# A change to a kernel

A Trainium2 kernel in raw Bass. Each change is traced through the code before it is run; then its result is given, and at the end why.

## The inputs

The reference program's inputs, by name, type and shape:

~~~text
x: float32 [100000, 128]
src: int32 [25000]
dst: int32 [25000]
L0_gnn_theta_w: float32 [128, 128]
L0_gnn_phi_w: float32 [128, 128]
L0_gnn_fc1_w: float32 [128, 128]
L0_gnn_bn0_g: float32 [128]
L0_gnn_bn0_b: float32 [128]
L0_gnn_bn1_g: float32 [128]
L0_gnn_bn1_b: float32 [128]
L1_gnn_W1l: float32 [128, 128]
L1_gnn_b1l: float32 [128]
L1_gnn_W1r: float32 [128, 128]
L1_gnn_W2l: float32 [128, 128]
L1_gnn_b2l: float32 [128]
L1_gnn_W2r: float32 [128, 128]
~~~

## The kernel

This version passes the check below. Parts that the changes do not touch are left out, as marked.

~~~python
import concourse.bass as bass
from concourse import mybir
from contextlib import ExitStack
def gnn_program(nc, x, src, dst, theta_w, phi_w, fc1_w, bn0_g, bn0_b, bn1_g, bn1_b,
                w1l, b1, w1r, w2l, b2, w2r, out):
    f32, i32, bf16, u8 = mybir.dt.float32, mybir.dt.int32, mybir.dt.bfloat16, mybir.dt.uint8
    ALU, ACT, AX = mybir.AluOpType, mybir.ActivationFunctionType, mybir.AxisListType
    P = 128
    N, C = x.shape
    E = src.shape[0]
    EPS = 1e-5
    T = 4
    CH = T * P
    CHUNKS = -(-E // CH)
    EP = CHUNKS * CH
    TILES = EP // P
    LASTN = E - (CHUNKS - 1) * CH
    B = 2
    Q = TILES // B
    G = 8
    UN = G * P
    UNITS = -(-N // UN)
# ... lines 23 to 25 left out
    assert E % P and CHUNKS % 2 == 1 and TILES == B * Q and Q <= P and N % PZ == 0 and UNITS == 2 * CHUNKS
# ... lines 27 to 32 left out
    xs_spill = scratch("xs_spill", [CHUNKS, P, CH], f32)
    xd_spill = scratch("xd_spill", [CHUNKS, P, CH], f32)
    mean0_tab = scratch("mean0_tab", [Z + EP, C], f32)
    t1_tab = scratch("t1_tab", [Z + EP, C], f32)
    base2 = scratch("base2", [CHUNKS, P, CH], f32)
    ctx = ExitStack()
    with ctx:
# ... lines 40 to 47 left out
        edge_cols = sb("edge_cols", [P, EP])
        same = sb("same", [P, EP], u8)
        ident = sb("ident", [P, P])
        centre = sb("centre", [P, P])
        w_in = sb("w_in", [P, 7, P])
        thT, phT, fcT = (sb(n, [P, P]) for n in ("thT", "phT", "fcT"))
        w1lT, w1rT, w2lT, w2rT = (sb(n, [P, P]) for n in ("w1lT", "w1rT", "w2lT", "w2rT"))
# ... lines 55 to 60 left out
        b2_rows = sb("b2_rows", [P, CH], bf16)
        ones_bf = sb("ones_bf", [P, P], bf16)
# ... lines 63 to 75 left out
        yT = sb("yT", [P, UN])
        hT = sb("hT", [P, UN])
        sq = sb("sq", [P, UN])
        ob = sb("ob", [P, 2, UN])
        bn = sb("bn", [P, G, 6])
        small = sb("small", [P, 8, G])
        g1 = sb("g1", [P, 2, 2 * CH])
        dx = sb("dx", [P, CH])
        dT = sb("dT", [P, 2, CH])
        bnE = sb("bnE", [P, CHUNKS, 6])
        mvE = sb("mvE", [P, 8])
        rl = sb("rl", [P, 2, CH])
        sc = sb("sc", [P, 2, CH])
        tr = sb("tr", [P, 2, CH])
        PA = pb("PA", [P, UN])
        PC = pb("PC", [P, UN])
        PE_ = [pb(f"PE{k}", [P, CH]) for k in range(4)]
        def ge(e, s, v):
            if not (isinstance(v, int) and v <= 0):
                e.wait_ge(s, v)
# ... lines 96 to 98 left out
        def steps(e, first, last, body, head=2, tail=0):
            i = first
            while i < last and (i < first + head or i % 2):
                body(i, i // 2, i % 2)
                i += 1
            stop = max(i // 2, (last - tail) // 2)
            if stop > i // 2:
                with e.Fori(i // 2, stop) as j:
                    body(j * 2, j, 0)
                    body(j * 2 + 1, j, 1)
            for i in range(2 * stop if stop > i // 2 else i, last):
                body(i, i // 2, i % 2)
        def prev(i, j, p):
# ... lines 112 to 117 stand in the diff
            return ap.rearrange("p (t c) -> p t c", t=n)
        def cols(i):
            return bass.ds(i * CH, CH)
        s_apart = sem("waited")
        s_par, s_tlay, s_w = sem("params_loaded"), sem("targets_loaded"), sem("weights_loaded")
        s_pad, s_pads = sem("pad_tiles_set"), sem("padded_rows_written")
        s_zero, s_same, s_sameb = sem("tables_zeroed"), sem("same_row_written"), sem("same_loaded")
        s_id, s_cst = sem("identity_built"), sem("constants_set")
        s_row, s_dv, s_rowT, s_carry, s_carryT = (sem(n) for n in (
            "row_ready", "dve_setup", "row_transposed", "carry_ready", "carry_transposed"))
        s_lay, s_layT, s_idx = sem("layout_ready"), sem("layout_transposed"), sem("indices_ready")
        s_wc, s_wT, s_wR, s_b2 = (sem(n) for n in ("weights_centred", "weights_transposed", "weights_ready", "b2_ready"))
        b_x, b_st = sems("unit_loaded"), sems("unit_stored")
        b_z, b_bn, b_q = sem("z_ready"), sem("unit_stats"), sem("unit_stats_sum")
        b_var, b_std, b_r, b_y = (sem(n) for n in ("var_ready", "std_ready", "rstd_ready", "y_ready"))
        b_T, b_yT, b_w1, b_h, b_w2 = (sem(n) for n in ("y_transposed", "yT_ready", "w1_done", "h_ready", "w2_done"))
        b_sq, b_red, b_std2, b_r2, b_out = (sem(n) for n in ("squares_ready", "squares_summed", "std2_ready", "rstd2_ready", "unit_out"))
        p_idx = sem("indices_staged")
        e_g, e_sp = sems("x_rows_gathered"), sems("x_rows_spilled")
        e_dd, e_T, e_ev, e_mm, e_c, e_bn = (sem(n) for n in (
            "difference_ready", "rows_transposed", "columns_ready", "edge_product", "edge_copied", "edge_stats"))
# ... lines 139 to 147 left out
        l_T, l_ev, l_sc, l_t, l_tu, l_h, l_hr, l_w2, l_b = (sem("l_" + n) for n in (
# ... lines 149 to 155 left out
        rl_i = sq[:, :]
        def lay_i(k):
            return tiles(ob[:, k // 2, (k % 2) * HALF:(k % 2) * HALF + B * P].bitcast(i32), B)[0:Q]
        def lay(k):
            t = (xb[:, 0], xb[:, 1], yb, yT, hT)[k // 4] if k >= 8 else xb[:, k // 4]
            return tiles(t[:, (k % 4) * B * P:(k % 4) * B * P + B * P], B)[0:Q]
        START, S_, EIDX, SCAN, CNT, INV, ENDF, DM, DSC, XDI, SRCF, ONE = range(12)
        SAME8 = tiles(dT[:, 0, 0:B * P // 4].bitcast(u8), B)[0:Q]
        carry = sc[0:1, 0, 0:TILES + 1]
        row_ps = PE_[0][0:1, 0:TILES]
        carry_ps = PE_[1][0:Q, 0:B]
        lay_ps = PA
        block = ctx.enter_context(nc.Block())
        def unit_rows(t, u):
            at = N - UN if isinstance(u, int) and u == UNITS - 1 else u * UN
            return t[bass.ds(at, UN), :].rearrange("(p g) c -> p (g c)", p=P)
        def chunk_rows(tab, i):
            return tab[bass.ds(i * CH + Z, CH), :].rearrange("(t p) c -> p t c", p=P)
        @block.sync
        def _(sp):
# ... lines 176 to 178 left out
            sp.dma_start(dst_pad[bass.ds(1, E)], dst).then_inc(s_pads, 16)
            sp.dma_start(src_pad[bass.ds(0, E)], src).then_inc(s_pads, 16)
            sp.dma_start(dst_pad[bass.ds(0, 1)].rearrange("(a n) -> a n", a=1), idx_stage[0:1, 0, 0:1]).then_inc(s_pads, 16)
            sp.dma_start(dst_pad[bass.ds(1 + E, EP + 1 - E)].rearrange("(a n) -> a n", a=1),
                         pos_idx[0:1, 0:EP + 1 - E]).then_inc(s_pads, 16)
            sp.dma_start(src_pad[bass.ds(E, EP - E)].rearrange("(a n) -> a n", a=1),
                         row_of[0:1, 0:EP - E]).then_inc(s_pads, 16)
            sp.wait_ge(s_pads, 80)
            for k in range(3):
                sp.dma_start(lay_i(k), dst_pad[bass.ds(k, EP)].rearrange("(b q n) -> q b n", b=B, q=Q)).then_inc(s_tlay, 16)
# ... lines 189 to 191 left out
            sp.dma_start(b2_all[:, :], b2.rearrange("(a n) -> a n", a=1).to_broadcast([P, C])).then_inc(s_par, 16)
# ... lines 193 to 196 left out
            sp.dma_start(position.rearrange("(p n) a -> p (n a)", p=PZ),
                         edge_cols[0:PZ, 0:N // PZ].bitcast(i32)).then_inc(s_zero, 16)
            sp.dma_start(mean0_tab[0:Z, :], edge_cols[:, 0:C]).then_inc(s_zero, 16)
            sp.dma_start(t1_tab[0:Z, :], edge_cols[:, 0:C]).then_inc(s_zero, 16)
            sp.wait_ge(s_idx, 1)
            def load_unit(u, j, p):
                ge(sp, b_y, u - 1)
                sp.dma_start(xb[:, p, :], unit_rows(x, u)).then_inc(b_x[p], 16)
            def store_unit(u, j, p):
                ge(sp, b_out, u + 1)
                if isinstance(u, int) and u == UNITS - 1:
                    sp.wait_ge(b_st[1 - p], 16 * (j + 1))
                sp.dma_start(unit_rows(out, u), ob[:, p, :]).then_inc(b_st[p], 16)
            load_unit(0, 0, 0)
            def edge1(i, j, p):
                load_unit(*following(i, j, p))
                sp.wait_ge(e_g[p], 128 * (j + 1))
                sp.dma_start(xs_spill[i] if isinstance(i, int) else xs_spill[bass.ds(i, 1)].rearrange("a p n -> (a p) n"),
                             g1[:, p, 0:CH]).then_inc(e_sp[p], 16)
                sp.dma_start(xd_spill[i] if isinstance(i, int) else xd_spill[bass.ds(i, 1)].rearrange("a p n -> (a p) n"),
                             g1[:, p, CH:2 * CH]).then_inc(e_sp[p], 16)
                if isinstance(i, int) and i == 0:
                    return
                store_unit(*prev(i, j, p))
            steps(sp, 0, CHUNKS, edge1)
            def store_mean0(i, j, p):
                sp.wait_ge(k_m, i + 1)
                sp.dma_start(chunk_rows(mean0_tab, i), tiles(tr[:, p, :], T)).then_inc(k_st[p], 16)
            steps(sp, 0, CHUNKS, store_mean0)
            def dense(u, j, p):
                if not (isinstance(u, int) and u == UNITS - 1):
                    load_unit(*following(u, j, p))
                store_unit(*prev(u, j, p))
            steps(sp, CHUNKS, UNITS, dense, tail=2)
            store_unit(UNITS - 1, (UNITS - 1) // 2, (UNITS - 1) % 2)
            sp.wait_ge(k_st[0], 16 * ((CHUNKS + 1) // 2))
            sp.wait_ge(k_st[1], 16 * (CHUNKS // 2))
            sp.wait_ge(e_sp[0], 32 * ((CHUNKS + 1) // 2))
            sp.wait_ge(e_sp[1], 32 * (CHUNKS // 2))
            sp.wait_ge(b_y, UNITS)
            def at(t, i):
                return t[i] if isinstance(i, int) else t[bass.ds(i, 1)].rearrange("a p n -> (a p) n")
            def load5(i, j, p):
                ge(sp, l_x, i - 1)
# ... lines 241 to 259 stand in the diff
            def load6(i, j, p):
                ge(sp, o_z, i - 1)
                sp.dma_start(xb[:, p, 0:CH], at(base2, i)).then_inc(o_b[p], 16)
            steps(sp, 0, CHUNKS, load6)
        @block.gpsimd
        def _(gp):
            gp.memset(ident[:, :], 0.0).then_inc(s_id, 1)
            gp.wait_ge(s_id, 1)
            gp.affine_select(out=ident[:, :], in_=ident[:, :], compare_op=ALU.not_equal, fill=1.0,
                             base=0, pattern=[[-1, P]], channel_multiplier=1).then_inc(s_id, 1)
            gp.iota(lay(EIDX), [[Q * P, B], [1, P]], base=0, channel_multiplier=P,
                    allow_small_or_imprecise_dtypes=True).then_inc(s_id, 1)
# ... lines 272 to 276 left out
            def rows(i, j, p):
# ... lines 278 to 280 left out
                gp.tensor_copy(idx_stage[:, p, :], gather1[:, i, :] if isinstance(i, int)
                               else gather1[:, bass.ds(i, 1), :].rearrange("p a n -> p (a n)")).then_inc(p_idx, 1)
                wait_apart(gp, p_idx, i + 1)
                for t in range(2 * T):
                    gp.indirect_dma_start(g1[:, p, t * C:(t + 1) * C], None, x,
                                          bass.IndirectOffsetOnAxis(ap=idx_stage[:, p, t:t + 1], axis=0)).then_inc(e_g[p], 16)
            steps(gp, 0, CHUNKS, rows)
            gp.wait_ge(s_zero, 48)
            P1 = CHUNKS
            def set_pos(i, j, p):
                ge(gp, q_set[p], 64 * j)
                gp.tensor_copy(idx_stage[:, p, 0:T], scat_idx[:, bass.ds(i * T, T)]).then_inc(p_idx, 1)
                gp.tensor_copy(val_stage[:, p, :], row_of[:, bass.ds(i * T, T)]).then_inc(p_idx, 1)
                wait_apart(gp, p_idx, P1 + 2 * i + 2)
                for t in range(T):
                    gp.indirect_dma_start(position, bass.IndirectOffsetOnAxis(ap=idx_stage[:, p, t:t + 1], axis=0),
# ... lines 297 to 299 left out
            steps(gp, 0, CHUNKS, set_pos)
# ... lines 301 to 303 left out
            def mask_pos(i, j, p):
# ... lines 305 to 307 left out
                gp.tensor_copy(pos_idx[:, bass.ds(i * T, T)], max_stage[:, p, :]).then_inc(q_max, 1)
            def get_pos(i, j, p):
                ge(gp, q_max, 2 * i - 2)
                gp.tensor_copy(idx_stage[:, p, 0:T], gather1[:, i, 0:T] if isinstance(i, int)
                               else gather1[:, bass.ds(i, 1), 0:T].rearrange("p a n -> p (a n)")).then_inc(p_idx, 1)
                wait_apart(gp, p_idx, P2 + i + 1)
                for t in range(T):
                    gp.indirect_dma_start(got_stage[:, p, t:t + 1], None, position,
                                          bass.IndirectOffsetOnAxis(ap=idx_stage[:, p, t:t + 1], axis=0)).then_inc(q_get[p], 16)
                if not (isinstance(i, int) and i == 0):
                    mask_pos(*prev(i, j, p))
            steps(gp, 0, CHUNKS, get_pos)
# ... lines 320 to 323 left out
            gp.wait_ge(b_st[0], 16 * (UNITS // 2))
            gp.wait_ge(b_st[1], 16 * (UNITS // 2))
            P3 = 4 * CHUNKS
            def gather5(i, j, p):
                ge(gp, l_x, i - 1)
                gp.tensor_copy(idx_stage[:, p, 0:T], pos_idx[:, bass.ds(i * T, T)]).then_inc(p_idx, 1)
                wait_apart(gp, p_idx, P3 + i + 1)
                for t in range(T):
                    gp.indirect_dma_start(ob[:, p, t * C:(t + 1) * C], None, mean0_tab,
                                          bass.IndirectOffsetOnAxis(ap=idx_stage[:, p, t:t + 1], axis=0)).then_inc(l_g[p], 16)
            steps(gp, 0, CHUNKS, gather5)
# ... lines 335 to 337 left out
            def gather6(i, j, p):
                ge(gp, o_h, i - 1)
                gp.tensor_copy(idx_stage[:, p, 0:T], pos_idx[:, bass.ds(i * T, T)]).then_inc(p_idx, 1)
                if isinstance(i, int) and i < 2:
# ... lines 342 to 344 left out
                for t in range(T):
                    gp.indirect_dma_start(g1[:, p, t * C:(t + 1) * C], None, t1_tab,
                                          bass.IndirectOffsetOnAxis(ap=idx_stage[:, p, t:t + 1], axis=0)).then_inc(o_g[p], 16)
            def scatter6(i, j, p):
                ge(gp, o_st[p], 64 * j)
                gp.wait_ge(o_out, i + 1)
                gp.tensor_copy(idx_stage[:, p, T:2 * T], scat_idx[:, bass.ds(i * T, T)]).then_inc(p_idx, 1)
                wait_apart(gp, p_idx, P4 + 2 * CHUNKS - 1 + i - (CHUNKS - 2) if isinstance(i, int) and i >= CHUNKS - 2 else P4 + 2 * i + 4)
                for t in range(T):
                    gp.indirect_dma_start(out, bass.IndirectOffsetOnAxis(ap=idx_stage[:, p, T + t:T + t + 1], axis=0),
                                          ob[:, p, t * C:(t + 1) * C], None, bounds_check=N - 1, oob_is_err=False).then_inc(o_st[p], 16)
            gather6(0, 0, 0)
            gather6(1, 0, 1)
            def turn6(i, j, p):
                gather6(i, j, p)
                scatter6(i - 2, j - 1, p)
            steps(gp, 2, CHUNKS, turn6, head=0)
            scatter6(CHUNKS - 2, (CHUNKS - 2) // 2, (CHUNKS - 2) % 2)
            scatter6(CHUNKS - 1, (CHUNKS - 1) // 2, (CHUNKS - 1) % 2)
            gp.wait_ge(o_st[0], 64 * ((CHUNKS + 1) // 2))
            gp.wait_ge(o_st[1], 64 * (CHUNKS // 2))
            gp.wait_ge(s_zero, 48)
        @block.scalar
# ... lines 368 to 396 stand in the diff
            act.activation(thT[:, :], PE_[2][:, 0:P], ACT.Copy).then_inc(s_wR, 1)
            act.activation(phT[:, :], PE_[2][:, P:2 * P], ACT.Copy).then_inc(s_wR, 1)
            act.activation(fcT[:, :], PE_[2][:, 2 * P:3 * P], ACT.Copy).then_inc(s_wR, 1)
            act.activation(w1lT[:, :], PE_[2][:, 3 * P:4 * P], ACT.Copy).then_inc(s_wR, 1)
            act.activation(w1rT[:, :], PE_[3][:, 0:P], ACT.Copy).then_inc(s_wR, 1)
            act.wait_ge(s_par, 96)
# ... lines 403 to 417 stand in the diff
            def edge2(i, j, p):
                ge(act, f_mm, i - 1)
                act.activation(rl[:, p, :], edge_cols[:, cols(i)], ACT.Relu, bias=mvE[:, 4:5], scale=mvE[:, 3:4]).then_inc(f_r, 1)
            steps(act, 0, CHUNKS, edge2)
            act.wait_ge(m_aff, 4)
            act.activation(mvE[:, 2:3], mvE[:, 1:2], ACT.Sqrt, bias=eps[:, 0:1]).then_inc(m_st, 1)
            act.wait_ge(m_aff, 6)
            def edge3(i, j, p):
                ge(act, k_sc, i - 1)
# ... lines 427 to 438 stand in the diff
                act.wait_ge(l_w2, i + 1)
                ge(act, l_bst[p], 16 * j)
                act.activation(rl[:, p, :], PE_[2][:, :], ACT.Copy).then_inc(l_b, 1)
            def edge5(i, j, p):
                act.wait_ge(l_var, i + 1)
                root(small[:, 3, :], small[:, 2, :], 1.0 / C, EPS).then_inc(l_std, 1)
                act.wait_ge(l_T, 2 * i + 1)
                act.activation(edge_cols[:, cols(i)], half(PA, 0), ACT.Copy).then_inc(l_ev, 1)
                act.wait_ge(l_T, 2 * i + 2)
                ge(act, l_w2, i - 1)
                act.activation(half(yT, p), half(PA, 1), ACT.Copy).then_inc(l_ev, 1)
                if not (isinstance(i, int) and i == 0):
                    h5(*prev(i, j, p))
            steps(act, 0, CHUNKS, edge5)
            h5(CHUNKS - 1, (CHUNKS - 1) // 2, (CHUNKS - 1) % 2)
            def root6(i, j, p):
# ... lines 455 to 465 stand in the diff
            act.wait_ge(l_bst[1], 16 * (CHUNKS // 2))
            steps(act, 0, CHUNKS, edge6)
            root6(CHUNKS - 1, (CHUNKS - 1) // 2, (CHUNKS - 1) % 2)
        @block.tensor
        def _(pe):
            pe.wait_ge(s_id, 2)
            pe.wait_ge(s_cst, 1)
            pe.wait_ge(s_row, 1)
            for b in range(B):
                last = pe.matmul(row_ps[:, b * Q:(b + 1) * Q], lay(SCAN)[:, b, P - 1:P], ident[0:Q, 0:Q], start=True, stop=True)
            last.then_inc(s_rowT, 1)
            pe.wait_ge(s_carry, 1)
            for b in range(B):
                last = pe.matmul(carry_ps[:, b:b + 1], carry[:, b * Q:(b + 1) * Q], ones1[:, :], start=True, stop=True)
            last.then_inc(s_carryT, 1)
            pe.wait_ge(s_lay, 1)
            for k, row in enumerate((INV, DSC, XDI, SRCF)):
                for b in range(B):
                    at = (k // 2) * HALF + ((k % 2) * B + b) * Q
                    last = pe.transpose(lay_ps[:, at:at + Q], lay(row)[:, b, :], ident[0:Q, 0:Q])
            last.then_inc(s_layT, 1)
            pe.wait_ge(s_wc, 1)
            for k, w in enumerate((0, 1, 2, 3, 4, 5, 6)):
                last = pe.transpose(PE_[2 + k // 4][:, (k % 4) * P:(k % 4 + 1) * P], w_in[:, w, :], ident[:, :])
            last.then_inc(s_wT, 1)
# ... lines 491 to 527 stand in the diff
                ge(pe, f_c, i - 1)
                pe.matmul(PE_[p][:, :], fcT[:, :], rl[:, p, :], start=True, stop=True).then_inc(f_mm, 1)
            steps(pe, 0, CHUNKS, edge2)
            def edge3(i, j, p):
                pe.wait_ge(k_sc, i + 1)
                ge(pe, k_m, i - 1)
                for t in range(T):
                    last = pe.transpose(PE_[p][:, t * P:(t + 1) * P], sc[:, p, t * P:(t + 1) * P], ident[:, :])
# ... lines 536 to 555 stand in the diff
                ge(pe, l_tu, i)
                for t in range(T):
                    last = pe.matmul(PE_[0][:, t * C:(t + 1) * C], sc[:, p, t * P:(t + 1) * P], w1lT[:, :], start=True, stop=True)
                last.then_inc(l_t, 1)
# ... lines 560 to 568 stand in the diff
                        last = pe.transpose(PA[:, t * P:(t + 1) * P], yb[:, t * P:(t + 1) * P], ident[:, :])
                    last.then_inc(l_T, 1)
# ... lines 571 to 579 stand in the diff
                pe.matmul(PE_[0][:, :], w1rT[:, :], edge_cols[:, cols(i)], start=True, stop=False)
                for t in range(T):
                    last = pe.matmul(PE_[0][:, t * P:(t + 1) * P], g1[:, p, t * C:(t + 1) * C], ident[:, :], start=False, stop=t == T - 1)
                last.then_inc(o_h, 1)
                pe.wait_ge(o_sc, i + 1)
                ge(pe, o_m, i)
                for t in range(T):
                    last = pe.matmul(PE_[1][:, t * C:(t + 1) * C], sc[:, p, t * P:(t + 1) * P], w2lT[:, :], start=True, stop=True)
                last.then_inc(o_a, 1)
            steps(pe, 0, CHUNKS, edge6)
        @block.vector
        def _(dve):
            n = [0]
# ... lines 593 to 599 left out
            link(dve.memset(edge_cols[:, 0:N // PZ], 0.0))
            dve.memset(lay(ONE), 1.0)
            dve.memset(ones_bf[:, :], 1.0)
            dve.memset(ones1[:, :], 1.0)
            dve.memset(carry[:, 0:1], 0.0)
            dve.memset(eps[:, :], EPS).then_inc(s_cst, 1)
# ... lines 606 to 639 left out
            dve.tensor_scalar(centre[:, :], ident[:, :], -1.0 / C, None, ALU.add)
            link(dve.tensor_reduce(w_mean[:, 0:2], w_in[:, 3:5, :], AX.X, ALU.add))
            link(dve.tensor_scalar(w_mean[:, 2:4], w_mean[:, 0:2], -1.0 / C, None, ALU.mult))
            dve.tensor_tensor(w_in[:, 3:5, :], w_in[:, 3:5, :], w_mean[:, 2:4].unsqueeze(2).to_broadcast([P, 2, P]), ALU.add).then_inc(s_wc, 1)
            dve.wait_ge(s_wT, 1)
            w2 = PE_[3][:, P:3 * P].rearrange("p (a c) -> p a c", a=2)
            link(dve.tensor_reduce(w_mean[:, 4:6], w2, AX.X, ALU.add))
            link(dve.tensor_scalar(w_mean[:, 6:8], w_mean[:, 4:6], -1.0 / C, None, ALU.mult))
            dve.tensor_scalar(w2lT[:, :], PE_[3][:, P:2 * P], w_mean[:, 6:7], None, ALU.add)
            dve.tensor_scalar(w2rT[:, :], PE_[3][:, 2 * P:3 * P], w_mean[:, 7:8], None, ALU.add).then_inc(s_wR, 2)
            dve.wait_ge(s_par, 96)
            link(dve.tensor_reduce(w_mean[:, 0:1], b2_all[:, :], AX.X, ALU.add))
            link(dve.tensor_scalar(w_mean[:, 1:2], w_mean[:, 0:1], -1.0 / C, None, ALU.mult))
# ... lines 653 to 660 left out
            dve.tensor_copy(b2_rows[:, :].rearrange("p (a c) -> p a c", a=4),
                            b2_part[:, 0:1, :].to_broadcast([P, 4, P])).then_inc(s_b2, 1)
            def spread(v, k):
                return v.unsqueeze(2).to_broadcast([P, k, C])
            def moments(z, k, s_bn, s_q, s_var, i):
                for t in range(k):
                    last = dve.bn_stats(bn[:, t, :], z[:, t * C:(t + 1) * C])
                last.then_inc(s_bn, 1)
                dve.wait_ge(s_bn, i + 1)
                dve.tensor_tensor(small[:, 0, 0:k], bn[:, 0:k, 1], bn[:, 0:k, 4], ALU.subtract)
                dve.tensor_tensor(small[:, 1, 0:k], bn[:, 0:k, 2], bn[:, 0:k, 5], ALU.add).then_inc(s_q, 1)
                dve.wait_ge(s_q, 2 * i + 1)
                dve.scalar_tensor_tensor(small[:, 4, 0:k], small[:, 0, 0:k], C / 4.0, small[:, 0, 0:k], ALU.mult, ALU.mult).then_inc(s_q, 1)
                dve.wait_ge(s_q, 2 * i + 2)
                dve.tensor_tensor(small[:, 2, 0:k], small[:, 4, 0:k], small[:, 1, 0:k], ALU.add).then_inc(s_var, 1)
            def unit_a(u, j, p):
                dve.wait_ge(b_x[p], 16 * (j + 1))
                dve.scalar_tensor_tensor(xb[:, p, :], xb[:, p, :], 0.0, xb[:, p, :], ALU.max, ALU.add).then_inc(b_z, 1)
                dve.wait_ge(b_z, u + 1)
                moments(xb[:, p, :], G, b_bn, b_q, b_var, u)
            def unit_b(u, j, p):
                dve.wait_ge(b_std, u + 1)
                dve.reciprocal(small[:, 7, :], small[:, 3, :]).then_inc(b_r, 1)
# ... lines 684 to 711 stand in the diff
                dve.wait_ge(m_st, k + 1)
                link(dve.reciprocal(mvE[:, 5:6], mvE[:, 2:3]))
                dve.tensor_tensor(mvE[:, 3:4], mvE[:, 5:6], par[:, g:g + 1], ALU.mult).then_inc(m_aff, 1)
                dve.wait_ge(m_aff, 3 * k + 2)
                link(dve.tensor_tensor(mvE[:, 6:7], mvE[:, 0:1], mvE[:, 3:4], ALU.mult))
                dve.tensor_tensor(mvE[:, 4:5], par[:, b:b + 1], mvE[:, 6:7], ALU.subtract).then_inc(m_aff, 1)
            norm(0, 1, 0)
            def edge2(i, j, p):
                dve.wait_ge(f_mm, i + 1)
                end = isinstance(i, int) and i == CHUNKS - 1
                dve.bn_stats(bnE[:, i, :] if isinstance(i, int) else bnE[:, bass.ds(i, 1), :].rearrange("p a n -> p (a n)"),
                             PE_[p][:, 0:LASTN if end else CH]).then_inc(e_bn, 1)
                dve.tensor_copy(edge_cols[:, cols(i)], PE_[p][:, :]).then_inc(f_c, 1)
            steps(dve, 0, CHUNKS, edge2, tail=1)
            dve.wait_ge(f_c, CHUNKS)
            norm(2, 3, 1)
            def mean0(i, j, p):
                dve.wait_ge(k_T, i + 1)
                ge(dve, k_st[p], 16 * j)
                dve.tensor_tensor(tiles(tr[:, p, :], T), tiles(PE_[p][:, :], T),
                                  spread(inv_cnt[:, bass.ds(i * T, T)], T), ALU.mult).then_inc(k_m, 1)
            dve.wait_ge(s_sameb, 32)
            def edge3(i, j, p):
                dve.wait_ge(k_r, i + 1)
                ge(dve, k_T, i - 1)
                ge(dve, k_sc, i)
                first = isinstance(i, int) and i == 0
                dve.tensor_tensor_scan(sc[:, p, :], same[:, cols(i)], rl[:, p, :],
                                       0.0 if first else sc[:, 1 - p, CH - 1:CH], ALU.mult, ALU.add).then_inc(k_sc, 1)
                if not first:
                    mean0(*prev(i, j, p))
            steps(dve, 0, CHUNKS, edge3)
            end = (CHUNKS - 1, (CHUNKS - 1) // 2, (CHUNKS - 1) % 2)
# ... lines 745 to 754 stand in the diff
                ge(dve, l_sc, i)
                first = isinstance(i, int) and i == 0
                dve.tensor_tensor_scan(sc[:, p, :], same[:, cols(i)], edge_cols[:, cols(i)],
                                       0.0 if first else sc[:, 1 - p, CH - 1:CH], ALU.mult, ALU.add).then_inc(l_sc, 1)
            def t1(i, j, p):
                dve.wait_ge(l_t, i + 1)
                ge(dve, l_tst[p], 16 * j)
                ge(dve, l_h, i - 1)
                dve.tensor_tensor(tiles(tr[:, p, :], T), tiles(PE_[0][:, :], T),
                                  spread(inv_cnt[:, bass.ds(i * T, T)], T), ALU.mult).then_inc(l_tu, 1)
            def edge5(i, j, p):
                first = isinstance(i, int) and i == 0
                dve.wait_ge(l_ld[p], 48 * (j + 1))
# ... lines 768 to 770 left out
                dve.tensor_tensor(hT[:, :], xb[:, p, :], ob[:, p, :], ALU.add).then_inc(l_z, 1)
                dve.wait_ge(l_z, i + 1)
                dve.scalar_tensor_tensor(sq[:, :], hT[:, :], 0.0, xb[:, p, :], ALU.max, ALU.add).then_inc(l_x, 1)
                dve.wait_ge(l_x, i + 1)
                moments(sq[:, :], G, l_bn, l_q, l_var, i)
                if not first:
                    sum1(*prev(i, j, p))
                dve.wait_ge(l_std, i + 1)
                dve.reciprocal(small[:, 7, :], small[:, 3, :]).then_inc(l_r, 1)
                dve.wait_ge(l_r, i + 1)
                dve.tensor_tensor(tiles(yb[:, :], G), tiles(sq[:, :], G), spread(small[:, 7, :], G), ALU.mult).then_inc(l_y, 1)
                if not first:
                    t1(*prev(i, j, p))
            steps(dve, 0, CHUNKS, edge5)
            sum1(*end)
            t1(*end)
            dve.wait_ge(l_bst[0], 16 * ((CHUNKS + 1) // 2))
            dve.wait_ge(l_bst[1], 16 * (CHUNKS // 2))
            dve.wait_ge(l_tst[0], 16 * ((CHUNKS + 1) // 2))
            dve.wait_ge(l_tst[1], 16 * (CHUNKS // 2))
            def sum_squares(i, j, p):
                dve.wait_ge(o_sq, i + 1)
                dve.tensor_reduce(small[:, 5, 0:T], tiles(half(sq, p), T), AX.X, ALU.add).then_inc(o_red, 1)
            def normalise(i, j, p):
                dve.wait_ge(o_std, i + 1)
                dve.reciprocal(small[:, 7, 0:T], small[:, 6, 0:T]).then_inc(o_rs, 1)
                ge(dve, o_st[p], 64 * j)
                dve.wait_ge(o_rs, i + 1)
# ... lines 799 to 819 stand in the diff
_NAMES = ['x', 'src', 'dst', 'L0_gnn_theta_w', 'L0_gnn_phi_w', 'L0_gnn_fc1_w', 'L0_gnn_bn0_g', 'L0_gnn_bn0_b',
          'L0_gnn_bn1_g', 'L0_gnn_bn1_b', 'L1_gnn_W1l', 'L1_gnn_b1l', 'L1_gnn_W1r', 'L1_gnn_W2l', 'L1_gnn_b2l',
          'L1_gnn_W2r']
def kernel(**inputs):
    import numpy as _np
    import concourse.bacc as _bacc
    from concourse import mybir as _mybir
    from concourse.bass_utils import run_bass_kernel_spmd as _run
    nc = _bacc.Bacc("TRN2", target_bir_lowering=False, num_devices=1)
    arrays, args = {}, []
    for name in _NAMES:
        a = _np.ascontiguousarray(inputs[name])
# ... lines 832 to 838 left out
~~~

## The check

Each version is built for the chip and then run in the instruction-level simulator with its race detector on. The run must end, and the outputs must be finite and agree with the reference within bounds. A version can fail by a data race, a semaphore race, a deadlock, NaN or inf, wrong values, a read of memory that it has not written, or a refusal by the build. The simulator fills memory that was never written with NaN and refuses most reads of bytes that still belong to an earlier tile. The race detector takes semaphore waits and drains, with what follows from them, as order. Queue order serves between TensorE's matmuls and transposes, except in the row-tile case below; on another engine it does not order a compute instruction's write after an earlier compute instruction's read, whatever the distance. It also counts as data races, when nothing orders them, two engines on one PSUM bank and 32-partition quadrant, reads included; two matmuls from different row tiles of one tiling mode into one bank and quadrant; and two Pool instructions in which different Q7 cores both read or both write the same 16 partitions, the cores being counted from each operand's start partition. A wait on an engine's compute instruction covers its earlier compute instructions. Most reads of SBUF or PSUM bytes last written under another tensor's name are refused, padding included.

## Change 1, to the kernel above

~~~diff
--- before.py
+++ after.py
@@ -112,6 +112,8 @@
             return (i - 1, (i - 1) // 2, 1 - p) if isinstance(i, int) else (i - 1, j - 1 + p, 1 - p)
         def following(i, j, p):
             return (i + 1, (i + 1) // 2, 1 - p) if isinstance(i, int) else (i + 1, j + p, 1 - p)
+        final = (CHUNKS - 1, (CHUNKS - 1) // 2, (CHUNKS - 1) % 2)
+        final_unit = (UNITS - 1, (UNITS - 1) // 2, (UNITS - 1) % 2)
         def half(t, h):
             return t[:, h * HALF:(h + 1) * HALF]
         def tiles(ap, n):
@@ -241,19 +243,24 @@
                 sp.dma_start(xb[:, p, 0:CH], at(xs_spill, i)).then_inc(l_ld[p], 16)
                 sp.dma_start(xb[:, p, CH:2 * CH], at(xd_spill, i)).then_inc(l_ld[p], 16)
                 sp.dma_start(tiles(ob[:, p, CH:2 * CH], T), chunk_rows(mean0_tab, i)).then_inc(l_ld[p], 16)
-            def store5(i, j, p):
+            def store_t1(i, j, p):
                 sp.wait_ge(l_tu, i + 1)
                 sp.dma_start(chunk_rows(t1_tab, i), tiles(tr[:, p, :], T)).then_inc(l_tst[p], 16)
+            def store_base(i, j, p):
                 sp.wait_ge(l_b, i + 1)
                 sp.dma_start(at(base2, i), rl[:, p, :]).then_inc(l_bst[p], 16)
             load5(0, 0, 0)
             def edge5(i, j, p):
                 if not (isinstance(i, int) and i == CHUNKS - 1):
                     load5(*following(i, j, p))
-                if not (isinstance(i, int) and i == 0):
-                    store5(*prev(i, j, p))
+                if not (isinstance(i, int) and i < 1):
+                    store_t1(*prev(i, j, p))
+                if not (isinstance(i, int) and i < 2):
+                    store_base(i - 2, j - 1, p)
             steps(sp, 0, CHUNKS, edge5, tail=1)
-            store5(CHUNKS - 1, (CHUNKS - 1) // 2, (CHUNKS - 1) % 2)
+            store_t1(*final)
+            store_base(*prev(*final))
+            store_base(*final)
             sp.wait_ge(l_bst[0], 16 * ((CHUNKS + 1) // 2))
             sp.wait_ge(l_bst[1], 16 * (CHUNKS // 2))
             sp.wait_ge(l_y, CHUNKS)
@@ -368,29 +375,26 @@
         def _(act):
             def root(o, i, s, e):
                 return act.activation(o, i, ACT.Sqrt, bias=eps[:, 0:1], scale=s)
-            def unit_front(u, j, p):
+            def unit_root1(u, j, p):
                 act.wait_ge(b_var, u + 1)
                 root(small[:, 3, :], small[:, 2, :], 1.0 / C, EPS).then_inc(b_std, 1)
-                first = isinstance(u, int) and u == 0
-                if not first:
-                    unit_squares(*prev(u, j, p))
-            def unit_squares(u, j, p):
-                act.wait_ge(b_w2, 2 * u + 2)
-                ge(act, b_red, u)
-                act.activation(sq[:, :], PC[:, :], ACT.Square).then_inc(b_sq, 1)
-            def unit_root2(u, j, p):
-                act.wait_ge(b_red, u + 1)
-                root(small[:, 6, :], small[:, 5, :], 1.0 / C, EPS).then_inc(b_std2, 1)
-            def unit_back(u, j, p):
+            def unit_columns(u, j, p):
                 for h in range(2):
                     act.wait_ge(b_T, 2 * u + 1 + h)
                     ge(act, b_w2, 2 * u - 1 + h)
                     act.activation(half(yT, h), half(PA, h), ACT.Copy).then_inc(b_yT, 1)
-                if not (isinstance(u, int) and u == 0):
-                    unit_root2(*prev(u, j, p))
+            def unit_hidden(u, j, p):
                 for h in range(2):
                     act.wait_ge(b_w1, 2 * u + 1 + h)
                     act.activation(half(hT, h), half(PA, h), ACT.Relu, bias=par[:, 4:5]).then_inc(b_h, 1)
+            def unit_squares(u, j, p):
+                ge(act, b_red, u)
+                for h in range(2):
+                    act.wait_ge(b_w2, 2 * u + 1 + h)
+                    act.activation(half(sq, h), half(PC, h), ACT.Square).then_inc(b_sq, 1)
+            def unit_root2(u, j, p):
+                act.wait_ge(b_red, u + 1)
+                root(small[:, 6, :], small[:, 5, :], 1.0 / C, EPS).then_inc(b_std2, 1)
             act.wait_ge(s_cst, 1)
             act.wait_ge(s_wT, 1)
             act.wait_ge(s_wR, 2)
@@ -403,15 +407,21 @@
             act.wait_ge(s_sameb, 32)
             act.wait_ge(s_zero, 48)
             def edge1(i, j, p):
+                unit_columns(i, j, p)
+                if not (isinstance(i, int) and i == 0):
+                    unit_root2(*prev(i, j, p))
                 act.wait_ge(e_T, i + 1)
                 ge(act, e_mm, i)
                 act.activation(dT[:, 0, :], PE_[0][:, :], ACT.Copy).then_inc(e_ev, 1)
                 act.activation(dT[:, 1, :], PE_[1][:, :], ACT.Copy).then_inc(e_ev, 1)
-                unit_front(i, j, p)
+                unit_hidden(i, j, p)
                 act.wait_ge(e_mm, i + 1)
                 act.activation(edge_cols[:, cols(i)], PE_[2][:, :], ACT.Copy).then_inc(e_c, 1)
-                unit_back(i, j, p)
-            steps(act, 0, CHUNKS, edge1)
+                if not (isinstance(i, int) and i == CHUNKS - 1):
+                    unit_root1(*following(i, j, p))
+                unit_squares(i, j, p)
+            unit_root1(0, 0, 0)
+            steps(act, 0, CHUNKS, edge1, tail=1)
             act.wait_ge(m_aff, 1)
             act.activation(mvE[:, 2:3], mvE[:, 1:2], ACT.Sqrt, bias=eps[:, 0:1]).then_inc(m_st, 1)
             act.wait_ge(m_aff, 3)
@@ -427,12 +437,15 @@
                 act.activation(rl[:, p, :], edge_cols[:, cols(i)], ACT.Relu, bias=mvE[:, 4:5], scale=mvE[:, 3:4]).then_inc(k_r, 1)
             steps(act, 0, CHUNKS, edge3)
             def dense(u, j, p):
-                unit_front(u, j, p)
-                unit_back(u, j, p)
-            steps(act, CHUNKS, UNITS, dense)
-            last = (UNITS - 1, (UNITS - 1) // 2, (UNITS - 1) % 2)
-            unit_squares(*last)
-            unit_root2(*last)
+                unit_columns(u, j, p)
+                unit_root2(*prev(u, j, p))
+                unit_hidden(u, j, p)
+                if not (isinstance(u, int) and u == UNITS - 1):
+                    unit_root1(*following(u, j, p))
+                unit_squares(u, j, p)
+            unit_root1(CHUNKS, CHUNKS // 2, CHUNKS % 2)
+            steps(act, CHUNKS, UNITS, dense, tail=1)
+            unit_root2(*final_unit)
             def h5(i, j, p):
                 act.wait_ge(l_h, i + 1)
                 act.activation(dT[:, 0, :], PE_[1][:, :], ACT.Relu, bias=par[:, 4:5]).then_inc(l_hr, 1)
@@ -455,11 +468,11 @@
                 act.wait_ge(o_red, i + 1)
                 root(small[:, 6, 0:T], small[:, 5, 0:T], 1.0 / C, EPS).then_inc(o_std, 1)
             def edge6(i, j, p):
+                if not (isinstance(i, int) and i == 0):
+                    root6(*prev(i, j, p))
                 act.wait_ge(o_h, i + 1)
                 ge(act, o_sc, i - 1)
                 act.activation(rl[:, p, :], PE_[0][:, :], ACT.Relu, bias=par[:, 4:5]).then_inc(o_r, 1)
-                if not (isinstance(i, int) and i == 0):
-                    root6(*prev(i, j, p))
                 act.wait_ge(o_z, i + 1)
                 act.activation(half(sq, p), tr[:, p, :], ACT.Square).then_inc(o_sq, 1)
             act.wait_ge(l_bst[0], 16 * ((CHUNKS + 1) // 2))
@@ -491,37 +504,46 @@
             pe.wait_ge(s_wR, 7)
             pe.wait_ge(s_b2, 1)
             pe.wait_ge(s_idx, 1)
-            def unit(u, j, p):
+            def unit_transpose(u, j, p):
                 pe.wait_ge(b_y, u + 1)
                 for h in range(2):
                     ge(pe, b_h, 2 * u - 1 + h)
                     for t in range(4 * h, 4 * h + 4):
                         last = pe.transpose(PA[:, t * P:(t + 1) * P], yb[:, t * P:(t + 1) * P], ident[:, :])
                     last.then_inc(b_T, 1)
+            def unit_w1(u, j, p):
                 for h in range(2):
                     pe.wait_ge(b_yT, 2 * u + 1 + h)
                     pe.matmul(half(PA, h), w1rT[:, :], half(yT, h), start=True, stop=True).then_inc(b_w1, 1)
+            def unit_w2(u, j, p):
                 ge(pe, b_out, u)
                 for h in range(2):
-                    pe.wait_ge(b_h, 2 * u + 1 + h)
                     pe.matmul(half(PC, h), ones_bf[:, :], b2_rows[:, :], start=True, stop=False)
                     for t in range(4 * h, 4 * h + 4):
-                        o = PC[:, t * P:(t + 1) * P]
-                        pe.matmul(o, hT[:, t * P:(t + 1) * P], w2rT[:, :], start=False, stop=False)
-                        last = pe.matmul(o, yT[:, t * P:(t + 1) * P], centre[:, :], start=False, stop=t % 4 == 3)
+                        pe.matmul(PC[:, t * P:(t + 1) * P], yT[:, t * P:(t + 1) * P], centre[:, :], start=False, stop=False)
+                for h in range(2):
+                    pe.wait_ge(b_h, 2 * u + 1 + h)
+                    for t in range(4 * h, 4 * h + 4):
+                        last = pe.matmul(PC[:, t * P:(t + 1) * P], hT[:, t * P:(t + 1) * P], w2rT[:, :], start=False, stop=t % 4 == 3)
                     last.then_inc(b_w2, 1)
+            def unit(u, j, p):
+                unit_transpose(u, j, p)
+                unit_w1(u, j, p)
+                unit_w2(u, j, p)
             def edge1(i, j, p):
+                unit_transpose(i, j, p)
                 pe.wait_ge(e_dd, i + 1)
                 for t in range(T):
                     pe.transpose(PE_[0][:, t * P:(t + 1) * P], dx[:, t * C:(t + 1) * C], ident[:, :])
                 for t in range(T):
                     last = pe.transpose(PE_[1][:, t * P:(t + 1) * P], g1[:, p, t * C:(t + 1) * C], ident[:, :])
                 last.then_inc(e_T, 1)
+                unit_w1(i, j, p)
                 pe.wait_ge(e_ev, 2 * i + 2)
                 ge(pe, e_c, i)
                 pe.matmul(PE_[2][:, :], thT[:, :], dT[:, 0, :], start=True, stop=False)
                 pe.matmul(PE_[2][:, :], phT[:, :], dT[:, 1, :], start=False, stop=True).then_inc(e_mm, 1)
-                unit(i, j, p)
+                unit_w2(i, j, p)
             steps(pe, 0, CHUNKS, edge1)
             def edge2(i, j, p):
                 pe.wait_ge(f_r, i + 1)
@@ -536,20 +558,22 @@
                 last.then_inc(k_T, 1)
             steps(pe, 0, CHUNKS, edge3)
             steps(pe, CHUNKS, UNITS, unit)
+            def head5(i, j, p):
+                pe.wait_ge(l_ev, 2 * i + 2)
+                ge(pe, l_hr, i)
+                pe.matmul(PE_[1][:, :], w1rT[:, :], half(yT, p), start=True, stop=False)
+                ge(pe, l_b, i)
+                pe.matmul(PE_[2][:, :], ones_bf[:, :], b2_rows[:, :], start=True, stop=False)
+                for t in range(T):
+                    pe.matmul(PE_[2][:, t * P:(t + 1) * P], yT[:, p * CH + t * P:p * CH + (t + 1) * P], centre[:, :], start=False, stop=False)
             def tail5(i, j, p):
                 pe.wait_ge(l_tu, i + 1)
-                ge(pe, l_hr, i)
-                pe.matmul(PE_[1][:, :], w1rT[:, :], half(yT, p), start=True, stop=False)
                 for t in range(T):
                     last = pe.matmul(PE_[1][:, t * P:(t + 1) * P], tr[:, p, t * C:(t + 1) * C], ident[:, :], start=False, stop=t == T - 1)
                 last.then_inc(l_h, 1)
                 pe.wait_ge(l_hr, i + 1)
-                ge(pe, l_b, i)
-                pe.matmul(PE_[2][:, :], ones_bf[:, :], b2_rows[:, :], start=True, stop=False)
-                for t in range(T):
-                    o = PE_[2][:, t * P:(t + 1) * P]
-                    pe.matmul(o, dT[:, 0, t * P:(t + 1) * P], w2rT[:, :], start=False, stop=False)
-                    last = pe.matmul(o, yT[:, p * CH + t * P:p * CH + (t + 1) * P], centre[:, :], start=False, stop=t == T - 1)
+                for t in range(T):
+                    last = pe.matmul(PE_[2][:, t * P:(t + 1) * P], dT[:, 0, t * P:(t + 1) * P], w2rT[:, :], start=False, stop=t == T - 1)
                 last.then_inc(l_w2, 1)
             def project5(i, j, p):
                 pe.wait_ge(l_sc, i + 1)
@@ -560,9 +584,9 @@
             def edge5(i, j, p):
                 first = isinstance(i, int) and i == 0
                 if not first:
+                    head5(*prev(i, j, p))
                     project5(*prev(i, j, p))
                 pe.wait_ge(l_y, i + 1)
-                ge(pe, l_sc, i)
                 ge(pe, l_ev, 2 * i)
                 for h in range(2):
                     for t in range(4 * h, 4 * h + 4):
@@ -571,9 +595,9 @@
                 if not first:
                     tail5(*prev(i, j, p))
             steps(pe, 0, CHUNKS, edge5)
-            end = (CHUNKS - 1, (CHUNKS - 1) // 2, (CHUNKS - 1) % 2)
-            project5(*end)
-            tail5(*end)
+            head5(*final)
+            project5(*final)
+            tail5(*final)
             def edge6(i, j, p):
                 pe.wait_ge(o_g[p], 64 * (j + 1))
                 ge(pe, o_r, i)
@@ -684,28 +708,35 @@
                 ge(dve, b_T, 2 * u)
                 dve.wait_ge(b_r, u + 1)
                 dve.tensor_tensor(tiles(yb[:, :], G), tiles(xb[:, p, :], G), spread(small[:, 7, :], G), ALU.mult).then_inc(b_y, 1)
-            def unit_c(u, j, p):
-                dve.wait_ge(b_sq, u + 1)
+            def unit_sums(u, j, p):
+                dve.wait_ge(b_sq, 2 * u + 2)
                 dve.tensor_reduce(small[:, 5, :], tiles(sq[:, :], G), AX.X, ALU.add).then_inc(b_red, 1)
+            def unit_out(u, j, p):
                 dve.wait_ge(b_std2, u + 1)
                 dve.reciprocal(small[:, 0, :], small[:, 6, :]).then_inc(b_r2, 1)
                 ge(dve, b_st[p], 16 * j)
                 dve.wait_ge(b_r2, u + 1)
                 dve.tensor_tensor(tiles(ob[:, p, :], G), tiles(PC[:, :], G), spread(small[:, 0, :], G), ALU.mult).then_inc(b_out, 1)
+            def edge_stats(i, j, p):
+                dve.wait_ge(e_c, i + 1)
+                end = isinstance(i, int) and i == CHUNKS - 1
+                dve.bn_stats(bnE[:, i, :] if isinstance(i, int) else bnE[:, bass.ds(i, 1), :].rearrange("p a n -> p (a n)"),
+                             edge_cols[:, bass.ds(i * CH, LASTN if end else CH)]).then_inc(e_bn, 1)
             def edge1(i, j, p):
+                first = isinstance(i, int) and i == 0
+                if not first:
+                    unit_sums(*prev(i, j, p))
                 dve.wait_ge(e_g[p], 128 * (j + 1))
                 ge(dve, e_T, i)
                 dve.tensor_tensor(dx[:, :], g1[:, p, CH:2 * CH], g1[:, p, 0:CH], ALU.subtract).then_inc(e_dd, 1)
+                if not first:
+                    unit_out(*prev(i, j, p))
                 unit_a(i, j, p)
+                if not first:
+                    edge_stats(*prev(i, j, p))
                 unit_b(i, j, p)
-                dve.wait_ge(e_c, i + 1)
-                end = isinstance(i, int) and i == CHUNKS - 1
-                w = LASTN if end else CH
-                dve.bn_stats(bnE[:, i, :] if isinstance(i, int) else bnE[:, bass.ds(i, 1), :].rearrange("p a n -> p (a n)"),
-                             edge_cols[:, bass.ds(i * CH, w)]).then_inc(e_bn, 1)
-                if not (isinstance(i, int) and i == 0):
-                    unit_c(*prev(i, j, p))
-            steps(dve, 0, CHUNKS, edge1, tail=1)
+            steps(dve, 0, CHUNKS, edge1)
+            edge_stats(*final)
             def norm(g, b, k):
                 dve.wait_ge(e_bn, (k + 1) * CHUNKS)
                 dve.bn_aggr(mvE[:, 0:2], bnE[:, :, :].rearrange("p n s -> p (n s)")).then_inc(m_aff, 1)
@@ -745,10 +776,12 @@
             mean0(*end)
             def dense(u, j, p):
                 unit_a(u, j, p)
+                unit_sums(*prev(u, j, p))
                 unit_b(u, j, p)
-                unit_c(*prev(u, j, p))
+                unit_out(*prev(u, j, p))
             steps(dve, CHUNKS, UNITS, dense)
-            unit_c(UNITS - 1, (UNITS - 1) // 2, (UNITS - 1) % 2)
+            unit_sums(*final_unit)
+            unit_out(*final_unit)
             def sum1(i, j, p):
                 dve.wait_ge(l_ev, 2 * i + 1)
                 ge(dve, l_t, i - 1)
@@ -799,21 +832,20 @@
                 dve.tensor_tensor(tiles(ob[:, p, 0:CH], T), tiles(tr[:, p, :], T), spread(small[:, 7, 0:T], T), ALU.mult).then_inc(o_out, 1)
             def edge6(i, j, p):
                 first = isinstance(i, int) and i == 0
+                if not first:
+                    sum_squares(*prev(i, j, p))
+                    normalise(*prev(i, j, p))
                 dve.wait_ge(o_r, i + 1)
                 ge(dve, o_a, i - 1)
                 ge(dve, o_sc, i)
                 dve.tensor_tensor_scan(sc[:, p, :], same[:, cols(i)], rl[:, p, :],
                                        0.0 if first else sc[:, 1 - p, CH - 1:CH], ALU.mult, ALU.add).then_inc(o_sc, 1)
-                if not first:
-                    sum_squares(*prev(i, j, p))
                 dve.wait_ge(o_a, i + 1)
                 dve.tensor_tensor(tiles(dx[:, :], T), tiles(PE_[1][:, :], T),
                                   spread(inv_cnt[:, bass.ds(i * T, T)], T), ALU.mult).then_inc(o_m, 1)
                 dve.wait_ge(o_b[p], 16 * (j + 1))
                 dve.wait_ge(o_m, i + 1)
                 dve.tensor_tensor(tr[:, p, :], dx[:, :], xb[:, p, 0:CH], ALU.add).then_inc(o_z, 1)
-                if not first:
-                    normalise(*prev(i, j, p))
             steps(dve, 0, CHUNKS, edge6)
             sum_squares(*end)
             normalise(*end)
~~~

### Trace

1. The diff, hunk by hunk.
 - Tuples `final` and `final_unit` are added.
 - SP phase 5: `store5` is split into `store_t1` (`l_tu`, `tr`, `l_tst`) and `store_base` (`l_b`, `rl`, `l_bst`), the latter now two chunks late.
 - Scalar unit helpers are re-cut: `unit_root1`, `unit_columns`, `unit_hidden`, `unit_squares` (per half, two `b_sq` increments per unit) and `unit_root2`.
 - Scalar `edge1` gets a new order over `yT`, `hT`, `dT`, `edge_cols`, `sq`, `small`.
 - Scalar `dense` is reordered, with a `unit_root1(CHUNKS...)` in front.
 - Scalar `edge6`: `root6(prev)` moves to the front.
 - Tensor: `unit` is split in three, the `centre` products come before the `hT` products in `PC`, and `edge1` interleaves them.
 - Tensor phase 5: `head5` opens `PE_[1]` and `PE_[2]` early, and `ge(pe, l_sc, i)` is dropped.
 - Tensor: the end of phase 5 uses `final`.
 - Vector: `unit_c` is split into `unit_sums` and `unit_out`; `edge_stats` is one chunk late; `edge1` is reordered.
 - Vector `dense` is reordered.
 - Vector `edge6`: `sum_squares` and `normalise` of the previous chunk come first.

2. SP stores. At i=0 only `load5(1)` runs. At i=1 `store_t1(0)` is added, and at i=2 `store_t1(1)` and `store_base(0, 0, 0)`. At the last trip `store_base(CHUNKS-3)` runs, then `store_base(*prev(*final))` and `store_base(*final)` follow, so every chunk is stored once. Can the delay starve `rl`? `h5(i)` waits `ge(act, l_bst[p], 16 * j)`, which is the store of chunk i-2. SP issues that store in its trip i, after `store_t1(i-1)`. `store_t1(i-1)` needs `l_tu` i, from the vector trip i, whose load was issued in SP trip i-1. `h5(i)` itself belongs to scalar trip i+1. No cycle appears here.

3. Phase 5 on the tensor queue. Does dropping `ge(pe, l_sc, i)` free anything? `project5(prev)` just before it executes `pe.wait_ge(l_sc, i + 1)` with i-1, so `l_sc >= i` is already met. `head5(i-1)` overwrites `PE_[1]` after `l_hr >= i-1` and `PE_[2]` after `l_b >= i-1`, which are the reads of chunk i-2. It reads `half(yT, p)` after `l_ev >= 2i`. The scalar engine rewrites that half in trip i+1 after `l_w2 >= i`, which follows `tail5(i-1)` and so `head5(i-1)`. The open groups lie in separate banks (512 fp32 columns each), and `project5` and the transposes start in `PE_[0]` and `PA`. The Trainium skill's PSUM page limits a `first_mm` clear to the written bank and its quadrants, so the partial sums survive.

4. `unit_w2` in `PC`. Both halves are opened with `start=True` after `ge(pe, b_out, u)`, `centre` products are added, then `hT` products per half. Can `unit_squares` half 0 collide with the tensor writes? It reads after `b_w2 >= 2u+1`. Every half-0 write precedes that increment on the in-order queue, and what remains goes to half 1, another bank. `unit_out` reads all of `PC` after `b_std2 >= u+1`, hence after both squares. `yT` half h is rewritten after `b_w2 >= 2u-1+h`, which covers the earlier `centre` reads. This closes.

5. Now the order of waits between scalar and vector in phase 1. The scalar queue, beginning with `unit_root1(0, 0, 0)`:
 - root1(0): `act.wait_ge(b_var, u + 1)`, so `b_var >= 1`.
 - trip 0: `unit_columns(0)` (`b_T` 1, 2), `e_T >= 1`, `unit_hidden(0)` (`b_w1` 1, 2), `e_mm >= 1`, copy to `edge_cols`.
 - `unit_root1(*following(0, 0, 0))`, which is unit 1: `b_var >= 2`.
 - `unit_squares(0)`: `b_w2 >= 1`, `b_sq` becomes 1, then `b_w2 >= 2`, `b_sq` becomes 2.

 The vector queue:
 - trip 0: `e_g[0] >= 128`, difference, `unit_a(0)` raises `b_var` to 1, `unit_b(0)` raises `b_y` to 1.
 - trip 1: `unit_sums(*prev(...))`, which is unit 0: `dve.wait_ge(b_sq, 2 * u + 2)`, so `b_sq >= 2`.
 - then the difference, `unit_out(0)`, and `unit_a(1)`, whose `moments` raises `b_var` to 2.

6. Question: does `b_sq` reach 2 before scalar needs `b_var` at 2? `b_sq` is incremented in `unit_squares` alone, and `unit_squares(0)` stands after `unit_root1(1)` on the scalar queue. `b_var` is passed to `moments` only by `unit_a`, one increment per unit, and `unit_a(1)` stands after `unit_sums(0)` on the vector queue. The Trainium skill's TensorE page calls the ScalarE and VectorE queues strict FIFO, so neither engine passes its blocked wait. Scalar holds at `b_var >= 2` with the value 1, and vector holds at `b_sq >= 2` with the value 0. The cycle is closed.

7. Does trip 0 carry an exemption? `if not (isinstance(i, int) and i == CHUNKS - 1)` skips root1 only in the last trip. `first` is true only in vector trip 0. The escape would be CHUNKS = 1, but phase 6 calls `gather6(1, 0, 1)` and then `scatter6(CHUNKS - 2, ...)`, so with CHUNKS odd there are at least three chunks. Both waits exist.

8. Can another engine supply a missing count? The tensor queue in trip 0 finishes `unit_w2(0)` with `b_w2` = 2, then stops at `pe.wait_ge(b_y, u + 1)` for unit 1, which needs vector's `unit_b(1)`. SP and Pool increment neither `b_var` nor `b_sq`. Nothing breaks the cycle.

9. The contrast in `dense` confirms the reading. There the vector order is `unit_a(u)`, `unit_sums(prev)`, `unit_b(u)`, `unit_out(prev)`. Scalar's root1(u) before squares(u-1) is then met by `unit_a(u)`, and squares(u-1) meets `unit_sums(u-1)`. Only `edge1` places `unit_sums(prev)` ahead of `unit_a`.

10. Remaining places. `edge_stats(i-1)` waits `e_c >= i`, produced before scalar's root1, so it adds no cycle. In `edge6`, vector waits `o_sq` i and `o_std` i first. Scalar trip i-1 ends with the `o_sq` i increment and scalar trip i begins with `root6(i-1)`, whose wait is `o_red` i from `sum_squares(i-1)`. That one advances. Before the hang, for unit 0, `yT`, `hT`, `dT`, `PA` and `PC` are each written once and read behind `b_yT`, `b_h`, `e_ev`, `b_T`, `b_w1` or `b_w2`, so no earlier race shows. New operands are fp32 slices of the same tensors, so no refusal shows either.

11. Weighing. The only fault found is the scalar/vector cycle at unit 1, and it does not depend on timing: root1(1) needs `unit_a(1)`, which waits behind `unit_sums(0)`, which needs squares(0), which waits behind root1(1). The forecast is that the run stops early in phase 1 with scalar on `b_var` and vector on `b_sq`.

Verdict before the run: it deadlocks (chance of passing: 2 in 100).

### Result

The version deadlocked.

~~~text
DeadlockException: Deadlock detected!
simulate(): machine quiescent with 9 timeline(s) still parked — deadlock:
  Core 0: ACT waits for DVE, DVE waits for ACT.
  The program has branches, so an instruction said to be still to come may never run.
  Core 0: ACT is stuck at I-1264 (Activation, kernel.py:377): var_ready (Sem130) is 1 and must be >= 2. DVE I-2811 (TensorTensor, kernel.py:699) would add 1, but comes 17 instructions after I-2786, where DVE is stuck; 8 more instructions would add to it.
  Core 0: DVE is stuck at I-2786 (TensorReduce, kernel.py:713): squares_ready (Sem139) is 0 and must be >= 2. ACT I-1266 (Activation, kernel.py:394) would add 1, but comes 1 instruction after I-1264, where ACT is stuck; 23 more instructions would add to it.
  Core 0: PL is stuck at I-533 (EventSemaphore, just before kernel.py:288): difference_ready (Sem149) is 1 and must be >= 2. DVE I-2789 (TensorTensor, kernel.py:731) would add 1, but comes 2 instructions after I-2786, where DVE is stuck; 3 more instructions would add to it.
  Core 0: SP is stuck at I-95 (DMACopy, kernel.py:211): unit_out (Sem143) is 0 and must be >= 1. DVE I-2793 (TensorTensor, kernel.py:719) would add 1, but comes 4 instructions after I-2786, where DVE is stuck; 9 more instructions would add to it.
  Core 0: PE is stuck at I-1876 (EventSemaphor
~~~

## Trying a fix

Step 6 found it: ACT holds at `var_ready` 1 of 2, DVE at `squares_ready` 0 of 2. Moving `unit_sums` alone leaves a second cycle: `unit_out(i-1)` needs `unit_root2(i-1)`, behind `unit_columns(i)`, which needs `unit_b(i)`. The vector queue can follow `dense`. The message is cut at PE.

~~~diff
--- before.py
+++ after.py
@@ -725,15 +725,14 @@
             def edge1(i, j, p):
                 first = isinstance(i, int) and i == 0
-                if not first:
-                    unit_sums(*prev(i, j, p))
                 dve.wait_ge(e_g[p], 128 * (j + 1))
                 ge(dve, e_T, i)
                 dve.tensor_tensor(dx[:, :], g1[:, p, CH:2 * CH], g1[:, p, 0:CH], ALU.subtract).then_inc(e_dd, 1)
+                unit_a(i, j, p)
+                if not first:
+                    unit_sums(*prev(i, j, p))
+                    edge_stats(*prev(i, j, p))
+                unit_b(i, j, p)
                 if not first:
                     unit_out(*prev(i, j, p))
-                unit_a(i, j, p)
-                if not first:
-                    edge_stats(*prev(i, j, p))
-                unit_b(i, j, p)
             steps(dve, 0, CHUNKS, edge1)
             edge_stats(*final)
~~~

`unit_a(i)` now frees `unit_root1(i)` before `unit_sums(i-1)` waits, and `unit_b(i)` frees `unit_columns(i)` before `unit_out(i-1)` waits. No count changes. `small[:, 0]` is shared by `unit_out` and `moments`, but the `b_bn` and `b_q` waits order both uses. Phases 5 and 6, which the hang hid, trace without a cycle; left-out setup waits and their aliased tensors remain the main risk. Chance of passing: 88 in 100.

The patched version passed the check.

The run confirms that the phase 1 order ends and that phases 5 and 6 pass; it was not run on a chip. That `unit_sums` alone would leave a second cycle rests on the code. The patch cures both waits without added order. It gives up the early places of `unit_sums` and `unit_out`. Scalar `edge1` could instead run squares and root2 of a unit before `unit_root1` of the next (untested).

## Why change 1 failed

The rule comes from the code plus the Trainium skill's TensorE page: the ScalarE and VectorE queues are strict FIFO, so two engines that each wait for a result queued behind the other's wait both stop. By that rule a chip would hang too (not run).

Before the change, vector `edge1` called `unit_c(*prev(i, j, p))` last, behind `unit_a` and `unit_b`. That one place met both scalar waits: `unit_a` fed the root that precedes the squares, and `unit_b` fed the columns that precede `unit_root2`. The patched order keeps both properties with the call split in two.

The trace in hindsight. The forecast of the trace was right. Step 6 decided it, with step 7 showing that both waits exist.

Step 10 is false in saying that "`PA` and `PC` are each written once" for unit 0. `PA` is written twice, by `unit_transpose` and then by `unit_w1`; `PC` gets the `b2_rows`, `centre` and `hT` products. The guard on the `PA` rewrite, `b_yT`, is printed, the `PC` products follow one another on the tensor queue, and the finding does not depend on the phrase.

Step 11 calls the cycle at unit 1 "the only fault found". The trace did not follow `unit_out(i-1)` to `unit_root2(i-1)`, which stands behind `unit_columns(i)` and so behind `unit_b(i)`.

The first result says nothing on phases 5 and 6 in steps 2, 3 and 10, since the run stopped before them. The patched version went through them and passed.

To carry over. When steps are re-ordered on in-order engines, list the queues with their waits and increments over neighbouring trips. An engine may wait for another's next-unit result before it gives its own, as scalar does in the patched version. The fault is a cycle: the awaited increment stands behind a wait that needs, directly or through a third engine, an increment queued behind the first wait. After one cycle is found, go on down the queues: a second may stand behind it.
